# A change to a kernel

A Trainium2 kernel in raw Bass. Each change is traced through the code before it is run; then its result is given, and at the end why.

## The inputs

From the reference program:

~~~python
kernel_name = 'mk_adj_ffn_d2_adj_r2_249f7d'
~~~

The reference program's inputs, by name, type and shape:

~~~text
x: float32 [2048, 128]
adj: float32 [2048, 2048]
L0_gnn_gat_W: float32 [3, 128, 128]
L0_gnn_gat_a: float32 [3, 256, 1]
L0_gnn_edge_Wih: float32 [384, 128]
L0_gnn_edge_Whh: float32 [384, 128]
L0_gnn_edge_bih: float32 [384]
L0_gnn_edge_bhh: float32 [384]
L0_gnn_node_Wih: float32 [384, 128]
L0_gnn_node_Whh: float32 [384, 128]
L0_gnn_node_bih: float32 [384]
L0_gnn_node_bhh: float32 [384]
L0_ffn_W_fx: float32 [512, 128]
L0_ffn_b_fx: float32 [512]
L0_ffn_W_x: float32 [512, 128]
L0_ffn_b_x: float32 [512]
L0_ffn_W_slice: float32 [64, 64]
L0_ffn_b_slice: float32 [64]
L0_ffn_temperature: float32 [1, 8, 1, 1]
L0_ffn_hy_in_w: float32 [1168, 512]
L0_ffn_hy_conv_w: float32 [640, 3]
L0_ffn_hy_conv_b: float32 [640]
L0_ffn_hy_dt_bias: float32 [8]
L0_ffn_hy_A_log: float32 [8]
L0_ffn_hy_D: float32 [8]
L0_ffn_hy_fcD_w: float32 [8, 512]
L0_ffn_hy_norm_w: float32 [512]
L0_ffn_hy_out_w: float32 [512, 512]
L0_ffn_out_w: float32 [128, 512]
L0_ffn_out_b: float32 [128]
L1_gnn_H_v: float32 [128, 1]
L1_ffn_gamma: float32 [128]
L1_ffn_beta: float32 [128]
L1_ffn_Wr: float32 [128, 8]
L1_ffn_br: float32 [8]
L1_ffn_W1: float32 [8, 128, 256]
L1_ffn_b1: float32 [8, 256]
L1_ffn_W2: float32 [8, 256, 128]
L1_ffn_b2: float32 [8, 128]
~~~

## The kernel

This version passes the check below. Parts that the changes do not touch are left out, as marked.

~~~python
from contextlib import ExitStack
import numpy as np
import concourse.bass as bass
from concourse import mybir
ALU = mybir.AluOpType
ACT = mybir.ActivationFunctionType
AX = mybir.AxisListType
F32 = mybir.dt.float32
BF16 = mybir.dt.bfloat16
U8 = mybir.dt.uint8
P = 128
N = 2048
D = 128
NT = N // P
CH = 512
NC = N // CH
TC = CH // P
HEADS = 3
NS = 2 * HEADS
K = NT * HEADS
# ... lines 21 to 27 left out
G = 64
DI = 512
CB = DI // P
# ... lines 31 to 43 left out
def reached(eng, sem, value):
    if isinstance(value, int) and value <= 0:
        return
    eng.wait_ge(sem, value)
def graph_block(nc: bass.Bass, a: dict, out: bass.AP):
    ctx = ExitStack()
    with ctx:
        def sb(name, shape, dt=F32):
            return ctx.enter_context(nc.sbuf_tensor(name, shape, dt))
        def sem(name):
            return ctx.enter_context(nc.semaphore(name))
        ps = ctx.enter_context(nc.psum_tensor("ps", [P, 8, CH], F32))
        ident = sb("ident", [P, P])
        noteye = sb("noteye", [P, P])
        eps_col = sb("eps_col", [P, 1])
        table_in = sb("table_in", [P, 1])
        xr = sb("xr", [P, NT, D])
        hrow = sb("hrow", [P, NT, D])
        hT = sb("hT", [P, N])
        nsT = sb("nsT", [P, N])
        hW = sb("hW", [P, NT, HEADS * D])
        eb = sb("eb", [P, NS, N])
        arow = sb("arow", [P, 2, N])
        nb = sb("nb", [P, N])
        mneg = sb("mneg", [P, N], U8)
        ring = sb("ring", [P, RING, N])
        pat = sb("pat", [P, 2, N])
        esT = hrow[:, :, :].rearrange("p t d -> p (t d)")
        def cutter(area, size):
            at = [0]
            def piece(n):
                at[0] += n
                assert at[0] <= size, at
                return area[:, at[0] - n:at[0]]
            return piece
        st6 = sb("st6", [P, NT * 6])[:, :].rearrange("p (t s) -> p t s", t=NT)
        mv = sb("mv", [P, NT * 2])[:, :].rearrange("p (t s) -> p t s", t=NT)
        std = sb("std", [P, NT])[:, :]
        rstd = sb("rstd", [P, NT])[:, :]
        gatWT = sb("gatWT", [P, HEADS * D])[:, :]
        gatA = sb("gatA", [P, NS])[:, :].rearrange("p (s h) -> p s h", s=2)
        wa = sb("wa", [P, NS])[:, :]
        WT = [sb(f"WT{k}", [P, 3 * D])[:, :] for k in range(4)]
        gb = sb("gb", [P, 12])[:, :].rearrange("p (k g) -> p k g", k=4)
        gbs = sb("gbs", [P, 6])[:, :].rearrange("p (k g) -> p k g", k=2)
        diag = sb("diag", [P, NT])[:, :]
        mn = sb("mn", [P, RING])[:, :]
        den = sb("den", [P, RING])[:, :]
# ... lines 92 to 99 stand in the diff
        n_one = sb("n_one", [P, 1])
        any_neg = sb("any_neg", [1, 1], mybir.dt.int32)
        parts = ring[:, 4, 0:NT * 96].bitcast(BF16).rearrange(
            "p (v t q) -> p v t q", v=2, t=NT)
        sel = ring[:, 5, 0:NS * P].rearrange("p (q m) -> p q m", q=NS)
        piece5 = cutter(ring[:, 5, NS * P:N], N - NS * P)
        gatW = piece5(HEADS * D)
        uu = [piece5(NT * NS).rearrange("p (t q) -> p t q", t=NT) for _ in range(4)]
        gr, gz = ([pat[:, 1, (2 * u + k) * CH:(2 * u + k + 1) * CH] for u in range(2)] for k in range(2))
        gts = [[ring[:, slot, u * CH:(u + 1) * CH] for u in range(2)] for slot in (5, 2)]
        swT = eb[:, 0:CB, :]
        sw = [ring[:, t % 4, (t // 4) * CH:(t // 4 + 1) * CH] for t in range(8)]
        hWf = hW[:, :, :].rearrange("p t d -> p (t d)")
        cut_h = cutter(hWf, NT * HEADS * D)
        ZX = 2 * DI + 2 * G + 2 * SLOPES
        in_wT = cut_h(CB * ZX).rearrange("p (k n) -> p k n", k=CB)
        wx = cut_h(SLOPES * D).rearrange("p (h d) -> p h d", h=SLOPES)
        wsT = cut_h(G)
        outT = eb[:, 4, :].rearrange("p (k n) -> p k n", k=CB)
        cutf = cutter(eb[:, 5, :], N)
        fcDT = cutf(CB * SLOPES).rearrange("p (k h) -> p k h", k=CB)
        headsel = cutf(DI)[0:SLOPES, :].rearrange("p (m c) -> p m c", m=CB)
        d_head, skip8 = cutf(1)[0:SLOPES, :], cutf(G)[0:SLOPES, :]
        cut4 = cutter(ring[:, 4, :], N)
        wfxT, w_slice, b_slice = cut4(DI), cut4(DI), cut4(DI)
        outwT = cut4(CB * D).rearrange("p (m d) -> p m d", m=CB)
        cut5 = cutter(ring[:, 5, :], N)
# ... lines 127 to 130 left out
        b_parts = pat[:, 0, 2 * DI:2 * DI + 3 * DI // 2].bitcast(BF16).rearrange("p (n m) -> p n m", n=3)
        b_rest = [pat[:, 0, k * DI:(k + 1) * DI] for k in range(2)]
# ... lines 133 to 139 left out
        cutn = cutter(nb, N)
        outb = cutn(D)
# ... lines 142 to 144 left out
        hy = [ring[:, k, 2 * CH:4 * CH] for k in range(4)]
# ... lines 146 to 156 left out
        cutp = cutter(pat[:, 0, :], N)
# ... lines 158 to 160 left out
        val = pat[:, 1, 0:CB * D].rearrange("p (m d) -> p m d", m=CB)
        sbn = eb[:, 0, :]
        xrow = eb[:, 3, :].rearrange("p (t d) -> p t d", t=NT)
        hv_cols = nsT[:, 0:D]
        cute = cutter(nsT[:, D:N], N - D)
        wexp = [(cute(HID), cute(HC * D).rearrange("p (c d) -> p c d", c=HC)) for _ in range(2)]
        wr, hv, gamma, beta = cute(EXPERTS), cute(1), cute(1), cute(1)
        b1 = cute(EXPERTS * HC).rearrange("p (e c) -> p e c", e=EXPERTS)
        b2, br, prio = cute(D), cute(EXPERTS), cute(EXPERTS)
        hid = pat[:, :, 0:2 * CH].rearrange("p u (c n) -> p u c n", c=HC)
        cutr = cutter(nb, N)
        route, top, hot1, hot2, wfull = (cutr(NT * EXPERTS).rearrange("p (t e) -> p t e", t=NT) for _ in range(5))
        v1, v2, ky, ew, w1 = (cutr(NT) for _ in range(5))
        wT = eb[0:EXPERTS, 1, :]
        OUT_COUNT = 16 * NC
        ld_x = [sem(f"ld_x{q}") for q in range(NC)]
        ld_c, ld_gat, ld_gru = sem("ld_c"), sem("ld_gat"), sem("ld_gru")
        aT_in = [sem(f"aT_in{s}") for s in range(3)]
        dve_seq, u_sb = sem("dve_seq"), sem("u_sb")
        out_stored = sem("out_stored")
        ln_bn, ln_stats, ln_std, ln_rstd, ln_row, ln_tp, ln_hT = (
            sem("ln_" + s) for s in ("bn", "stats", "std", "rstd", "row", "tp", "hT"))
        aggregated = [0]
# ... lines 184 to 189 stand in the diff
            sem("gru_" + s) for s in ("mm", "r", "z", "t", "n", "out"))
        gbs_ok, gru_sum = sem("gbs_ok"), sem("gru_sum")
        row_in = [sem("row_in0"), sem("row_in1")]
        row_free, picked, s_ready, z_ready, p_ready = (
            sem(s) for s in ("row_free", "picked", "s_ready", "z_ready", "p_ready"))
        prep = sem("prep")
        e_copied, tp_ready, tp_out, mm_done, es_acc = (
            sem(s) for s in ("e_copied", "tp_ready", "tp_out", "mm_done", "es_acc"))
        rd_ok = sem("rd_ok")
        es_tp, es_T = sem("es_tp"), sem("es_T")
        x1_tp, x1_ok = sem("x1_tp"), sem("x1_ok")
        ld_slice, ld_hy = sem("ld_slice"), sem("ld_hy")
        hy_pe, hy_dve, hy_act = sem("hy_pe"), sem("hy_dve"), sem("hy_act")
        lg_mm, lg_max, lg_sub, lg_exp, lg_sum, sw_ok, sw_sum, sw_tp, sw_T, x2_mm, x2_ok, outb_ok = (
            sem(x) for x in ("lg_mm", "lg_max", "lg_sub", "lg_exp", "lg_sum", "sw_ok", "sw_sum", "sw_tp", "sw_T",
                             "x2_mm", "x2_ok", "outb_ok"))
        ones_ok, lg_total, b_rows_ok, pool_seq = sem("ones_ok"), sem("lg_total"), sem("b_rows_ok"), sem("pool_seq")
        ld_moe, ld_exp = sem("ld_moe"), [sem("ld_exp0"), sem("ld_exp1")]
        hv_ok, sc_mm, sc_ok = sem("hv_ok"), sem("sc_mm"), sem("sc_ok")
        row2_in = [sem(f"row2_in{u}") for u in range(2)]
        g_prod, g_mask, g_min, g_score, g_exp, g_tp, g_out, g_mm, g_den, x3_ok = (
            sem("g_" + x) for x in ("prod", "mask", "min", "score", "exp", "tp", "out", "mm", "den", "x3_ok"))
        r_mm, r_dlt, r_exp, r_w, r_tp, r_wT, b2_mm, b2_ok = (
            sem(x) for x in ("r_mm", "r_dlt", "r_exp", "r_w", "r_tp", "r_wT", "b2_mm", "b2_ok"))
        up_mm, gelu_ok, down_mm, acc_ok = sem("up_mm"), sem("gelu_ok"), sem("down_mm"), sem("acc_ok")
# ... lines 215 to 220 left out
        loop_waits = sem("loop_waits")
        def waited(eng):
            eng.sem_inc(loop_waits, 1)
        block = ctx.enter_context(nc.Block())
        @block.sync
        def _(sp):
            for q in range(NC):
                sp.dma_start(xr[:, q * TC:(q + 1) * TC, :],
                             a["x"][q * CH:(q + 1) * CH, :].rearrange("(t p) d -> p t d", p=P)).then_inc(ld_x[q], 16)
                if q == 0:
                    sp.dma_start(ident[:, :], a["ident"]).then_inc(ld_c, 16)
                    sp.dma_start(noteye[:, :], a["noteye"]).then_inc(ld_c, 16)
                if q == 1:
                    sp.dma_start(aT[0], a["adjT"][0:P, :]).then_inc(aT_in[0], 16)
                if q == 2:
                    sp.dma_start(gatWT, a["gat_WT"]).then_inc(ld_gat, 16)
                    sp.dma_start(gatA, a["gat_a"]).then_inc(ld_gat, 16)
            sp.dma_start(aT[1], a["adjT"][P:2 * P, :]).then_inc(aT_in[1], 16)
            sp.dma_start(gatW, a["gat_W"]).then_inc(ld_gat, 16)
            sp.dma_start(sel[0:96, :, :], a["sel"]).then_inc(ld_gat, 16)
            for j in range(NT):
                if j >= 3:
                    sp.wait_ge(aT_used, j - 2)
                    sp.wait_ge(masks_ok, j - 2)
                if j >= 2:
                    sp.dma_start(aT[j % 3], a["adjT"][j * P:(j + 1) * P, :]).then_inc(aT_in[j % 3], 16)
                if j == 2:
                    for k in range(4):
                        sp.dma_start(WT[k], a["gru_WT"][k]).then_inc(ld_gru, 16)
                    sp.dma_start(gb, a["gru_b"]).then_inc(ld_gru, 16)
                    sp.dma_start(diag, a["diag"]).then_inc(ld_gru, 16)
            def rows(t, u, i):
                reached(sp, p_ready, 3 * (t - 1))
                sp.dma_start(arow[:, u, :], a["adj_t"][t, :, :] if isinstance(t, int) else
# ... lines 255 to 260 stand in the diff
            sp.wait_ge(es_T, NT)
            for to, name in ((wx[0:64, :, :], "wx"), (wsT[0:64, :], "wsT"), (bx[0:64, :], "bx"), (bsl, "b_slice"),
                             (temp, "temp")):
                sp.dma_start(to, a[name]).then_inc(ld_slice, 16)
            for to, name in HY_LOADS:
                sp.dma_start(to, a[name]).then_inc(ld_hy, 16)
            def rows2(t, u, i):
                reached(sp, g_prod, t - 1)
                reached(sp, g_mask, t - 1)
                sp.dma_start(arow[:, u, :], a["adj_t"][t, :, :] if isinstance(t, int) else
                             a["adj_t"][bass.ds(t, 1), :, :].rearrange("a p n -> (a p) n")).then_inc(row2_in[u], 16)
            rows2(0, 0, 0)
            rows2(1, 1, 0)
            sp.wait_ge(x1_tp, NC)
            for to, name in MOE_LOADS:
                sp.dma_start(to, a[name]).then_inc(ld_moe, 16)
            def expert(e, u):
                reached(sp, down_mm, 4 * (e - 1))
                for to, name in ((wexp[u][0], "W1"), (wexp[u][1], "W2")):
                    src = a[name][e] if isinstance(e, int) else a[name][bass.ds(e, 1)].rearrange(
                        "a p n -> (a p) n" if name == "W1" else "a p c n -> (a p) c n")
                    sp.dma_start(to, src).then_inc(ld_exp[u], 16)
            expert(0, 0)
            expert(1, 1)
            with sp.Fori(1, NT // 2) as i:
                for u in range(2):
                    rows2(2 * i + u, u, i)
            with sp.Fori(1, EXPERTS // 2) as i:
                for u in range(2):
                    expert(2 * i + u, u)
            for q in range(NC):
                sp.wait_ge(acc_ok, NC * (EXPERTS - 1) + q + 1)
                sp.dma_start(out[q * CH:(q + 1) * CH, :].rearrange("(t p) d -> p t d", p=P),
                             xr[:, q * TC:(q + 1) * TC, :]).then_inc(out_stored, 16)
            sp.wait_ge(out_stored, 16 * NC)
        @block.scalar
        def _(act):
            def preload(function):
                act.activation(table_in[:, 0:1], eps_col[:, 0:1], function)
            def norm_std(n, q):
                cols = slice(q * TC, (q + 1) * TC)
                act.wait_ge(ln_stats, n * NC + q + 1)
                act.activation(std[:, cols], mv[:, cols, 1], ACT.Sqrt, bias=eps_col[:, 0:1]).then_inc(ln_std, 1)
            def norm_out(n, q, bank):
                act.wait_ge(ln_tp, n * NC + q + 1)
                scaled = {"scale": gamma, "bias": beta} if n == 3 else {}
                act.activation(hT[:, q * CH:(q + 1) * CH], ps[:, bank, :], ACT.Identity if n == 3 else ACT.Copy,
                               **scaled).then_inc(ln_hT, 1)
            def norm_T(n, banks):
                for q in range(NC):
                    norm_std(n, q)
                    norm_out(n, q, banks[q])
            for q in range(NC):
                norm_std(0, q)
                if q < 2:
# ... lines 316 to 330 stand in the diff
                reached(act, rd_ok, k - 5)
# ... lines 332 to 340 stand in the diff
                for q in range(NC):
                    u, c = q % 2, n * NC + q
                    b = GRU_BANK(q)
                    act.wait_ge(gru_mm, 4 * c + 1)
                    if q >= 2:
                        act.wait_ge(gru_out, c - 1)
                    act.activation(gr[u], ps[:, b, :], ACT.Sigmoid, bias=gbs[:, n, 0:1]).then_inc(gru_r, 1)
                    act.wait_ge(gru_mm, 4 * c + 2)
                    act.activation(gz[u], ps[:, b + 1, :], ACT.Sigmoid, bias=gbs[:, n, 1:2]).then_inc(gru_z, 1)
                    act.wait_ge(gru_t, c + 1)
                    act.activation(gt[u], gt[u], ACT.Tanh, bias=gb[:, 2 * n, 2:3]).then_inc(gru_n, 1)
                    if n == 0 and q in (0, 1):
                        exps(0, q + 1)
            exps(0, 0)
            gru(0)
            def evac(i, kk, first=False):
                k = 6 * i + kk
                for b in range(4):
                    if b == 0:
                        reached(act, mm_done, k - 1)
                    if first and kk == 1 and b == 0:
                        act.wait_ge(gru_out, NC)
                    act.wait_ge(tp_ready, 4 * k + b + 1)
                    act.activation(pat[:, kk % 2, b * CH:(b + 1) * CH], ps[:, b, :], ACT.Copy).then_inc(tp_out, 1)
            def es_out(t, u):
                act.wait_ge(es_tp, t + 1)
                waited(act)
                act.activation(esT[:, bass.ds(t * P, P)], ps[:, 6 + u, 0:P], ACT.Copy,
                               scale=1.0 / HEADS).then_inc(es_T, 1)
# ... lines 370 to 385 left out
            for q in range(NC):
                norm_out(1, q, (2, 3, 6, 7)[q])
                if q == 1:
                    act.wait_ge(pool_seq, 6)
                    for n in range(3):
                        act.activation(b_rows[32 * n:32 * n + 1, :], b_parts[32 * n:32 * n + 1, n, :],
                                       ACT.Copy).then_inc(b_rows_ok, 1)
            def sw_out(t):
                act.wait_ge(sw_tp, t + 1)
                act.activation(swT[:, :, t * P:(t + 1) * P], ps[:, t % 2, :].rearrange("p (m n) -> p m n", m=CB),
                               ACT.Copy).then_inc(sw_T, 1)
# ... lines 397 to 420 left out
            hyd("x_rows", act.activation(x2, ps[:, 4, :], ACT.Copy))
            preload(ACT.Sqrt)
            act.wait_ge(hy_pe, HY_PE["power"])
            hyd("rms_std", act.activation(rms, ps[:, 2, 0:G], ACT.Sqrt, scale=1.0 / DI, bias=eps_col[:, 0:1]))
            act.wait_ge(hy_pe, HY_PE["value"])
            hyd("value", act.activation(val, ps[:, 4, :].rearrange("p (m d) -> p m d", m=CB), ACT.Copy))
            def scores_out(g):
                act.wait_ge(sc_mm, g + 1)
                act.activation(sbn[:, g * CH:(g + 1) * CH], ps[:, g, :], ACT.Copy, scale=-1.0).then_inc(sc_ok, 1)
# ... lines 430 to 437 left out
            def g_exps(i, kk):
# ... lines 439 to 441 left out
                act.activation(ring[:, kk % 4, :], ring[:, kk % 4, :], ACT.Exp, bias=mn[:, kk % 4:kk % 4 + 1], scale=-1.0,
                               accum_out=den[:, kk % 4:kk % 4 + 1]).then_inc(g_exp, 1)
            def g_evac(i, kk):
                k = 4 * i + kk
                for b in range(4):
# ... lines 447 to 449 left out
                    act.activation(pat[:, kk % 2, b * CH:(b + 1) * CH], ps[:, b, :], ACT.Copy).then_inc(g_out, 1)
# ... lines 451 to 483 left out
            def router_T(g):
                act.wait_ge(r_tp, g + 1)
                act.activation(wT[:, g * CH:(g + 1) * CH], ps[0:EXPERTS, 6 + g % 2, :], ACT.Copy).then_inc(r_wT, 1)
# ... lines 487 to 498 left out
        def _(dve):
# ... lines 500 to 511 left out
            def finish(n, q):
                cols = slice(q * TC, (q + 1) * TC)
                dve.wait_ge(ln_std, n * NC + q + 1)
                dve.reciprocal(rstd[:, cols], std[:, cols]).then_inc(ln_rstd, 1)
# ... lines 516 to 521 left out
            def without_diagonal(j):
                dve.wait_ge(aT_in[j % 3], 16 * (j // 3 + 1))
                blk = aT[j % 3][:, j * P:(j + 1) * P]
                dve.tensor_tensor(blk, blk, noteye[:, :], ALU.mult).then_inc(aT_diag, 1)
            dve.memset(eps_col[:, :], EPS)
            link(dve.memset(parts, 0.0))
# ... lines 528 to 534 left out
                    finish(0, q - 1)
                if q == 2:
                    dve.wait_ge(ld_c, 32)
                    without_diagonal(0)
            dve.memset(n_one[:, :], 1.0)
            dve.memset(ones16[:, :], 1.0)
            link(dve.memset(b_rows, 0.0))
            dve.wait_ge(wa_mm, 1)
            dve.tensor_copy(wa, ps[:, 4, 0:NS]).then_inc(wa_sb, 1)
            swap = (slice(HEADS, NS), slice(0, HEADS))
            def part(c, src):
                dve.tensor_copy(parts[:, 0, :, 32 * c:32 * c + NS], src)
                dve.tensor_copy(parts[:, 1, :, 32 * c:32 * c + HEADS], src[:, :, swap[0]])
                return dve.tensor_copy(parts[:, 1, :, 32 * c + HEADS:32 * c + NS], src[:, :, swap[1]])
            def split():
                dve.wait_ge(u_mm, 1)
                dve.tensor_copy(uu[0], ps[:, 5, 0:NT * NS].rearrange("p (t q) -> p t q", t=NT)).then_inc(u_sb, 1)
                dve.wait_ge(u_sb, 1)
                link(part(0, uu[0]))
                link(dve.tensor_tensor(uu[1], uu[0], parts[:, 0, :, 0:NS], ALU.subtract))
                link(part(1, uu[1]))
                link(dve.tensor_tensor(uu[2], uu[1], parts[:, 0, :, 32:32 + NS], ALU.subtract))
                part(2, uu[2]).then_inc(parts_ok, 1)
# ... lines 558 to 565 stand in the diff
                dve.wait_ge(aT_diag, j + 1)
                masks_of(j)
                if j == 0:
                    without_diagonal(2)
                    split()
                elif j + 2 < NT:
                    without_diagonal(j + 2)
# ... lines 573 to 581 stand in the diff
                leaky(q)
            dve.wait_ge(ld_gru, 96)
            dve.tensor_tensor(gbs, gb[:, 0:4:2, :], gb[:, 1:4:2, :], ALU.add).then_inc(gbs_ok, 1)
            def gru_start(n, q):
                gt, u, c, b = gts[n], q % 2, n * NC + q, GRU_BANK(q)
                dve.wait_ge(gru_r, c + 1)
                dve.wait_ge(gru_mm, 4 * c + 3)
                link(dve.scalar_tensor_tensor(gt[u], ps[:, b + 2, :], gb[:, 2 * n + 1, 2:3], gr[u],
                                              ALU.add, ALU.mult))
                dve.wait_ge(gru_mm, 4 * c + 4)
                dve.tensor_tensor(gt[u], gt[u], ps[:, b + 3, :], ALU.add).then_inc(gru_t, 1)
            def gru_end(n, q):
                gt, u, c = gts[n], q % 2, n * NC + q
                cols = slice(q * CH, (q + 1) * CH)
                dve.wait_ge(gru_n, c + 1)
                dve.wait_ge(gru_z, c + 1)
                link(dve.tensor_tensor(gr[u], hT[:, cols], gt[u], ALU.subtract))
                link(dve.tensor_tensor(gr[u], gr[u], gz[u], ALU.mult))
                if n == 0:
                    dve.tensor_tensor(nsT[:, cols], gr[u], gt[u], ALU.add).then_inc(gru_out, 1)
                else:
                    dve.wait_ge(gru_sum, q + 1)
                    dve.tensor_tensor(nsT[:, cols], nsT[:, cols], gr[u], ALU.add).then_inc(gru_out, 1)
            def tile_prep(i, u, negatives):
                t = 2 * i + u
                dve.wait_ge(row_in[u], 16 * (i + 1))
                blk = arow[:, u, bass.ds(t * P, P)]
                dve.tensor_tensor(blk, blk, noteye[:, :], ALU.mult).then_inc(row_free, 1)
                dve.wait_ge(row_free, t + 1)
                if negatives:
                    dve.tensor_scalar(mneg[:, :], arow[:, u, :], 0.0, None, ALU.is_lt)
                dve.tensor_scalar(nb[:, :], arow[:, u, :], 0.0, NEG, ALU.is_equal, ALU.mult).then_inc(prep, 1)
                dve.wait_ge(prep, t + 1)
            def score(i, kk, negatives):
                h, s, k = kk % 3, kk % RING, 6 * i + kk
                reached(dve, tp_ready, 4 * (k - 5))
                if negatives:
                    dve.tensor_copy(ring[:, s, :], eb[:, h, :]).then_inc(e_copied, 1)
                    dve.wait_ge(e_copied, k + 1)
                    waited(dve)
                    dve.copy_predicated(ring[:, s, :], mneg[:, :], eb[:, HEADS + h, :]).then_inc(picked, 1)
                    dve.wait_ge(picked, k + 1)
                waited(dve)
                dve.tensor_tensor_reduce(ring[:, s, :], ring[:, s, :] if negatives else eb[:, h, :], nb[:, :], 1.0, FAR,
                                         ALU.add, ALU.min, mn[:, s:s + 1]).then_inc(s_ready, 1)
            def combine(i, kk):
# ... lines 628 to 633 left out
                o = ps[:, 4 + kk % 2, 0:D]
                if h == 0:
                    reached(dve, es_tp, 2 * i + u - 1)
                    dve.tensor_scalar(esb[:, u, :], o, rden[:, s:s + 1], None, ALU.mult).then_inc(es_acc, 1)
                else:
                    dve.wait_ge(es_acc, k)
                    dve.scalar_tensor_tensor(esb[:, u, :], o, rden[:, s:s + 1], esb[:, u, :],
                                             ALU.mult, ALU.add).then_inc(es_acc, 1)
            def steps(i, negatives, first=False):
                for kk in range(6):
                    if not (first and kk < 5):
                        if kk % 3 == 0:
                            tile_prep(i, kk // 3, negatives)
                        score(i, kk, negatives)
                    if not (first and kk < 4):
                        combine(i, kk - 4)
            def attention(negatives):
                tile_prep(0, 0, negatives)
                for kk in range(3):
                    score(0, kk, negatives)
                for q in range(NC + 1):
                    if q < NC:
                        gru_start(0, q)
# ... lines 657 to 663 stand in the diff
                        score(0, 4, negatives)
                dve.wait_ge(gru_out, NC)
                steps(0, negatives, first=True)
                with dve.Fori(1, NT // 2) as i:
                    steps(i, negatives)
                for kk in range(2, 6):
# ... lines 670 to 676 stand in the diff
                dve.wait_ge(eb_ok, NS)
                attention(True)
            count[0] = before
            with dve.Else():
                attention(False)
            def hyd(name, ins):
                ins.then_inc(hy_dve, 1)
                dve.wait_ge(hy_dve, HY_DVE[name])
            def first_residual(q):
                dve.wait_ge(x1_tp, q + 1)
                for t in chunk(q):
                    dve.scalar_tensor_tensor(xr[:, t, :], ps[:, GRU_BANK(q) + 3, (t % TC) * P:(t % TC + 1) * P],
                                             diag[:, t:t + 1], xr[:, t, :], ALU.mult, ALU.add).then_inc(x1_ok, 1)
                dve.wait_ge(x1_ok, (q + 1) * TC)
                for t in chunk(q):
                    stats(t)
                aggregate(1, chunk(q))
            by_head = lambda v: v.rearrange("p (h g) -> p h g", h=SLOPES)
            spread = lambda v: v.unsqueeze(2).broadcast_to([P, SLOPES, G])
            for q in range(NC):
                if q >= 1:
                    gru_end(1, q - 1)
# ... lines 699 to 710 left out
            dve.tensor_tensor(by_head(b_slice), by_head(ps[:, 1, :]),
                              bsl.unsqueeze(1).broadcast_to([P, SLOPES, G]), ALU.add).then_inc(hy_dve, 1)
# ... lines 713 to 719 left out
            for t in range(NT + 2):
# ... lines 721 to 724 left out
                if t >= 2:
                    dve.wait_ge(lg_exp, t - 1)
                    dve.tensor_reduce(rs8[(t - 2) % 4], by_head(sw[(t - 2) % 8]), AX.X, ALU.add).then_inc(lg_total, 1)
# ... lines 728 to 742 left out
            hyd("snorm_eps", dve.tensor_scalar(rsn, snorm, 1e-5, None, ALU.add))
# ... lines 744 to 746 left out
            halves = ((slice(0, 64), slice(0, 64)), (slice(64, 128), slice(64, 128)))
# ... lines 748 to 753 left out
            for n, (r, g) in enumerate(halves):
                hyd(f"tok{n}", dve.tensor_tensor(tokT[r, :, :], tps[r, :, g], tokb[r, :, :], ALU.add))
            dve.wait_ge(hy_pe, HY_PE["bcdt"])
            hyd("dt_in", dve.tensor_tensor(dt_s[0], ps[:, 3, 0:SLOPES], dtb, ALU.add))
# ... lines 758 to 761 left out
            hyd("dt", dve.scalar_tensor_tensor(dt_s[4], dt_s[0], 0.0, dt_s[3], ALU.max, ALU.add))
# ... lines 763 to 769 left out
            hyd("conv01", dve.tensor_tensor(cva, cva, cvt, ALU.add))
            hyd("conv2", dve.tensor_tensor(cvt, xp[:, :, 2:G + 2], tap(2), ALU.mult))
            hyd("conv012", dve.tensor_tensor(cva, cva, cvt, ALU.add))
            hyd("conv_b", dve.tensor_tensor(cva, cva, cb.unsqueeze(2).broadcast_to([P, 6, G]), ALU.add))
# ... lines 774 to 781 left out
            hyd("skip8", dve.tensor_scalar(skip8, ps[0:SLOPES, 7, CB * G:(CB + 1) * G], d_head, None, ALU.add))
# ... lines 783 to 787 left out
            cols = lambda v: v.unsqueeze(2).broadcast_to([P, CB, G])
            hyd("skip", dve.tensor_tensor(y1, skp, xs[:, 0:CB, 1:G + 1], ALU.mult))
            dve.wait_ge(hy_pe, HY_PE["y"])
            hyd("y", dve.tensor_tensor(y1, ps[:, 6, 0:CB * G].rearrange("p (k g) -> p k g", k=CB), y1, ALU.add))
# ... lines 792 to 796 left out
            hyd("ynw", dve.tensor_tensor(y1, y1, cols(nwcol), ALU.mult))
# ... lines 798 to 802 left out
            dve.tensor_copy(hv_cols, hv.broadcast_to([P, D])).then_inc(hv_ok, 1)
            for q in range(NC):
# ... lines 805 to 808 left out
                dve.tensor_tensor(rows_, ps[:, q % 4, :].rearrange("p (t d) -> p t d", t=TC), rows_,
                                  ALU.add).then_inc(x2_ok, 1)
# ... lines 811 to 818 left out
            for g in range(NC):
                cols = slice(g * CH, (g + 1) * CH)
                dve.wait_ge(sc_ok, g + 1)
                ins = dve.tensor_tensor(ring[:, 0, cols], arow[:, 0, cols], sbn[:, cols], ALU.mult)
            ins.then_inc(g_prod, 1)
            def g_scores(i, kk):
# ... lines 825 to 832 left out
                dve.tensor_tensor_reduce(ring[:, s, :], ring[:, s, :], nb[:, :], 1.0, FAR, ALU.add, ALU.min,
# ... lines 834 to 836 left out
            def g_combine(i, kk):
# ... lines 838 to 846 left out
                dve.scalar_tensor_tensor(x, ps[:, 4 + kk % 2, 0:D], rden[:, s:s + 1], x,
                                         ALU.mult, ALU.add).then_inc(x3_ok, 1)
# ... lines 849 to 877 left out
            link(dve.tensor_tensor(route, ps[:, 4, 0:NT * EXPERTS].rearrange("p (t e) -> p t e", t=NT), by_expert(br), ALU.add))
            for v, hot in ((v1, hot1), (v2, hot2)):
# ... lines 880 to 884 left out
                if hot is hot1:
                    link(dve.scalar_tensor_tensor(route, hot, -FAR, route, ALU.mult, ALU.add))
            dve.tensor_tensor(v2, v2, v1, ALU.subtract).then_inc(r_dlt, 1)
            dve.wait_ge(r_exp, 1)
            link(dve.tensor_scalar(w1, ew, 1.0, None, ALU.add))
# ... lines 890 to 893 left out
            dve.tensor_tensor(wfull, hot1, hot2, ALU.add).then_inc(r_w, 1)
            def add_b2(g):
# ... lines 896 to 898 left out
                dve.tensor_tensor(rows_, ps[:, 6 + g % 2, :].rearrange("p (t d) -> p t d", t=TC), rows_,
                                  ALU.add).then_inc(b2_ok, 1)
            def add_expert(i, v):
                for q in range(NC):
                    st = 8 * i + 4 * v + q
                    dve.wait_ge(down_mm, st + 1)
                    for j in range(TC):
                        t = q * TC + j
                        w = wfull[:, t, 2 * i + v:2 * i + v + 1] if isinstance(i, int) else wfull[:, t, bass.ds(2 * i + v, 1)]
                        ins = dve.scalar_tensor_tensor(xr[:, t, :], ps[:, 4 + q % 2, j * P:(j + 1) * P], w, xr[:, t, :],
                                                       ALU.mult, ALU.add)
# ... lines 910 to 925 left out
        def _(pool):
# ... lines 927 to 941 left out
            for q in range(NC):
                cols = slice(q * CH, (q + 1) * CH)
                pool.wait_ge(gru_n, NC + q + 1)
                pool.tensor_tensor(nsT[:, cols], nsT[:, cols], gts[1][q % 2], ALU.add).then_inc(gru_sum, 1)
# ... lines 946 to 960 left out
            def slice_sum(t):
# ... lines 962 to 964 left out
                else:
                    pool.wait_ge(sw_sum, t)
                    pool.tensor_tensor(swsum, swsum, sw[t % 8], ALU.add).then_inc(sw_sum, 1)
# ... lines 968 to 976 left out
            pool.tensor_tensor(xr[:, :, :], xr[:, :, :], outb.unsqueeze(1).broadcast_to([P, NT, D]),
                               ALU.add).then_inc(outb_ok, 1)
# ... lines 979 to 992 left out
        def _(pe):
# ... lines 994 to 1001 left out
            pe.wait_ge(ld_c, 32)
            def neighbour_sums(j):
                pe.wait_ge(aT_diag, j + 1)
                pe.wait_ge(ln_row, j + 1)
                for g in range(NC):
                    cols = slice(g * CH, (g + 1) * CH)
                    ins = pe.matmul(ps[:, g, :], hrow[:, j, :], aT[j % 3][:, cols],
                                    start=(j == 0), stop=(j == NT - 1))
                ins.then_inc(aT_used, 1)
            norm_turn(0, 0, 4)
            norm_turn(0, 1, 5)
            neighbour_sums(0)
            norm_turn(0, 2, 6)
            norm_turn(0, 3, 7)
            pe.wait_ge(ld_gat, 32)
            pe.wait_ge(ln_hT, 1)
            for h in range(HEADS):
                ins = pe.matmul(ps[:, 4, h:NS:HEADS], gatWT[:, h * D:(h + 1) * D], gatA[:, :, h], start=True, stop=True)
            ins.then_inc(wa_mm, 1)
            pe.wait_ge(wa_sb, 1)
            pe.wait_ge(ln_hT, NC)
            for t in range(NT):
                ins = pe.matmul(ps[:, 5, t * NS:(t + 1) * NS], hT[:, t * P:(t + 1) * P], wa, start=True, stop=True)
            ins.then_inc(u_mm, 1)
            neighbour_sums(1)
            for j in range(2, NT + 2):
                if j < NT:
                    neighbour_sums(j)
                if j >= 2:
                    m = j - 2
                    pe.wait_ge(masks_ok, m + 1)
                    if m == 0:
# ... lines 1034 to 1061 stand in the diff
                    b = GRU_BANK(q)
                    c = n * NC + q
# ... lines 1064 to 1073 stand in the diff
                        pe.wait_ge(gru_z, c - 1)
                        pe.wait_ge(gru_t, c - 1)
                    for gate in range(2):
                        w = slice(gate * D, (gate + 1) * D)
                        pe.matmul(ps[:, b + gate, :], WT[2 * n][:, w], srcT[:, cols], start=True, stop=False)
                        pe.matmul(ps[:, b + gate, :], WT[2 * n + 1][:, w], hT[:, cols],
                                  start=False, stop=True).then_inc(gru_mm, 1)
                    w = slice(2 * D, 3 * D)
                    pe.matmul(ps[:, b + 2, :], WT[2 * n + 1][:, w], hT[:, cols], start=True, stop=True).then_inc(gru_mm, 1)
                    if n == 1 and q >= 2:
                        pe.wait_ge(x1_ok, (q - 1) * TC)
                    pe.matmul(ps[:, b + 3, :], WT[2 * n][:, w], srcT[:, cols], start=True, stop=True).then_inc(gru_mm, 1)
                    if n == 1 and q >= 1:
                        if q == NC - 1:
                            slice_weights()
                        rows_turn(q - 1)
            def rows_turn(q):
                pe.wait_ge(gru_out, NC + q + 1)
                for t in range(q * TC, (q + 1) * TC):
                    ins = pe.transpose(ps[:, GRU_BANK(q) + 3, (t % TC) * P:(t % TC + 1) * P],
                                       nsT[:, t * P:(t + 1) * P], ident[:, :])
                ins.then_inc(x1_tp, 1)
            def slice_weights():
# ... lines 1097 to 1105 left out
            gru(0, nsT)
# ... lines 1107 to 1116 left out
            def attend(i, kk):
# ... lines 1118 to 1120 left out
                for j in range(NT):
                    ins = pe.matmul(ps[:, 4 + kk % 2, 0:D], pat[:, kk % 2, j * P:(j + 1) * P],
                                    hW[:, j, h * D:(h + 1) * D], start=(j == 0), stop=(j == NT - 1))
# ... lines 1124 to 1148 left out
            def logits(t):
# ... lines 1150 to 1158 left out
                pe.matmul(ps[:, LOGIT_BANKS[t % 3], :], hT[:, t * P:(t + 1) * P], w_slice, start=False, stop=True).then_inc(lg_mm, 1)
# ... lines 1160 to 1235 left out
            def node_scores(g):
                pe.wait_ge(hv_ok, 1)
                pe.wait_ge(ln_hT, 2 * NC + g + 1)
                pe.matmul(ps[:, g, :], hv_cols, hT[:, g * CH:(g + 1) * CH], start=True, stop=True).then_inc(sc_mm, 1)
# ... lines 1240 to 1264 left out
            def g_attend(i, kk):
# ... lines 1266 to 1268 left out
                for j in range(NT):
                    ins = pe.matmul(ps[:, 4 + kk % 2, 0:D], pat[:, kk % 2, j * P:(j + 1) * P], hrow[:, j, :],
# ... lines 1271 to 1285 left out
            def router_logits(q):
                pe.wait_ge(ln_hT, 3 * NC + q + 1)
                for t in range(q * TC, (q + 1) * TC):
                    ins = pe.matmul(ps[:, 4, t * EXPERTS:(t + 1) * EXPERTS], hT[:, t * P:(t + 1) * P], wr,
# ... lines 1290 to 1303 left out
            def up(i, v, q, first=False):
# ... lines 1305 to 1307 left out
                for c in range(HC):
                    if not (first and st < 2):
                        pe.wait_ge(gelu_ok, HC * (st - 2) + c + 1)
                    pe.matmul(ps[:, 2 * (q % 2) + c, :], wexp[v][0][:, c * P:(c + 1) * P], hT[:, q * CH:(q + 1) * CH],
# ... lines 1312 to 1359 left out
def lay_out(inputs):
# ... lines 1361 to 1363 left out
    T = lambda w: c(w.T)
    o = {"x": c(i["x"]), "adjT": c(adj.T), "adj_t": c(adj.reshape(NT, P, N)),
# ... lines 1366 to 1368 left out
    o["noteye"] = np.ones((P, P), np.float32)
    np.fill_diagonal(o["noteye"], 0)
    sel = np.zeros((96, NS, P), np.float32)
    for q in range(NS):
        sel[q::32, q, :] = 1
    o["sel"] = sel
    W = i["L0_gnn_gat_W"]
    o["gat_WT"] = c(W.transpose(2, 0, 1).reshape(D, HEADS * D))
    o["gat_W"] = c(W.transpose(1, 0, 2).reshape(D, HEADS * D))
    o["gat_a"] = c(i["L0_gnn_gat_a"].reshape(HEADS, 2, D).transpose(2, 1, 0))
    gru = ("L0_gnn_edge_", "L0_gnn_node_")
    o["gru_WT"] = c(np.stack([i[g + w].T for g in gru for w in ("Wih", "Whh")]))
    o["gru_b"] = c(np.stack([i[g + b].reshape(3, D) for g in gru for b in ("bih", "bhh")]).transpose(2, 0, 1))
    f = "L0_ffn_"
    across = lambda v, n: c(np.broadcast_to(v, (n,) + v.shape))
    cols = lambda v: c(v.reshape(-1, P).T)
    o["wx"] = c(i[f + "W_x"].reshape(SLOPES, 64, D).transpose(1, 0, 2))
# ... lines 1386 to 1392 left out
    o["bfx"] = cols(i[f + "b_fx"])
# ... lines 1394 to 1413 left out
    o["nwcol"] = cols(i[f + "hy_norm_w"])
# ... lines 1415 to 1424 left out
    o["W2"] = c(i[e + "W2"].reshape(EXPERTS, HC, P, D).transpose(0, 2, 1, 3))
    return o
def kernel(**inputs):
# ... lines 1428 to 1434 left out
    out = nc.dram_tensor("out_0", (N, D), F32, kind="ExternalOutput").ap()
# ... lines 1436 to 1438 left out
~~~

## The check

Each version is built for the chip and then run in the instruction-level simulator with its race detector on. The run must end, and the outputs must be finite and agree with the reference within bounds. A version can fail by a data race, a semaphore race, a deadlock, NaN or inf, wrong values, a read of memory that it has not written, or a refusal by the build. The simulator fills memory that was never written with NaN and refuses most reads of bytes that still belong to an earlier tile.

## Change 1, to the kernel above

~~~diff
--- before.py
+++ after.py
@@ -92,8 +92,8 @@
         rden = sb("rden", [P, RING])[:, :]
         esb = sb("esb", [P, 2 * D])[:, :].rearrange("p (u d) -> p u d", u=2)
         aT = [ring[:, s, :] for s in range(3)]
-        masks = hW[:, :, :].rearrange("p t n -> p (t n)").bitcast(BF16).rearrange(
-            "p (u s n) -> p u s n", u=3, s=2)
+        masks = pat[:, :, :].rearrange("p u n -> p (u n)").bitcast(BF16).rearrange(
+            "p (u n) -> p u n", u=4)
         mres = ring[:, 3, :]
         n_neg = sb("n_neg", [P, NT])
         n_neg1 = sb("n_neg1", [P, 1])
@@ -184,6 +184,9 @@
         wa_mm, wa_sb, u_mm, parts_ok = sem("wa_mm"), sem("wa_sb"), sem("u_mm"), sem("parts_ok")
         hw_mm, hw_sb = sem("hw_mm"), sem("hw_sb")
         aT_diag, neg_mm, neg_ok = sem("aT_diag"), sem("neg_mm"), sem("neg_ok")
+        neg_in = [sem(f"neg_in{u}") for u in range(3)]
+        neg_diag, neg_masks, neg_used, sums_ok = sem("neg_diag"), sem("neg_masks"), sem("neg_used"), sem("sums_ok")
+        minus_mm, minus_sb = sem("minus_mm"), sem("minus_sb")
         masks_ok, aT_used, masks_used, ns_sb, mres_sb = sem("masks_ok"), sem("aT_used"), sem("masks_used"), sem("ns_sb"), sem("mres_sb")
         bc_mm, bc_sb, eb_ok = sem("bc_mm"), sem("bc_sb"), sem("eb_ok")
         gru_mm, gru_r, gru_z, gru_t, gru_n, gru_out = (
@@ -255,6 +258,16 @@
                              a["adj_t"][bass.ds(t, 1), :, :].rearrange("a p n -> (a p) n")).then_inc(row_in[u], 16)
             rows(0, 0, 0)
             rows(1, 1, 0)
+            sp.wait_ge(neg_ok, 2)
+            negative = sp.value_load(any_neg[0:1, 0:1], min_val=0, max_val=N * N)
+            with sp.If(negative > 0):
+                for j in range(NT):
+                    if j == 0:
+                        sp.wait_ge(aT_used, NT)
+                        sp.wait_ge(masks_ok, NT)
+                    if j >= 3:
+                        sp.wait_ge(neg_masks, j - 2)
+                    sp.dma_start(aT[j % 3], a["adjT"][j * P:(j + 1) * P, :]).then_inc(neg_in[j % 3], 16)
             with sp.Fori(1, NT // 2) as i:
                 for u in range(2):
                     rows(2 * i + u, u, i)
@@ -316,15 +329,29 @@
                     norm_out(0, q, 4 + q)
             norm_out(0, 2, 6)
             norm_out(0, 3, 7)
+            def hw_out(j):
+                act.wait_ge(hw_mm, j + 1)
+                act.activation(hW[:, j, :], ps[:, 1 + j % 3, 0:HEADS * D], ACT.Copy).then_inc(hw_sb, 1)
             act.wait_ge(aT_used, NT)
-            act.wait_ge(masks_used, NT)
+            for g in range(NC):
+                act.activation(nsT[:, g * CH:(g + 1) * CH], ps[:, g, :], ACT.Copy).then_inc(ns_sb, 1)
+            for j in range(NT // 2):
+                hw_out(j)
+            act.wait_ge(sums_ok, 1)
             for g in range(NC):
                 act.activation(mres[0:96, g * CH:(g + 1) * CH], ps[0:96, 4 + g, :], ACT.Copy).then_inc(mres_sb, 1)
-                act.activation(nsT[:, g * CH:(g + 1) * CH], ps[:, g, :], ACT.Copy).then_inc(ns_sb, 1)
-            for n in range(NS * NC):
-                act.wait_ge(bc_mm, n + 1)
-                act.activation(eb[:, n // NC, (n % NC) * CH:(n % NC + 1) * CH], ps[:, n % 4, :], ACT.Copy,
-                               scale=-1.0).then_inc(bc_sb, 1)
+            for j in range(NT // 2, NT):
+                hw_out(j)
+            def broadcast_out(q, g, mm, out_sb, n):
+                act.wait_ge(mm, n + 1)
+                act.activation(eb[:, q, g * CH:(g + 1) * CH], ps[:, g, :], ACT.Copy, scale=-1.0).then_inc(out_sb, 1)
+            for n in range(HEADS * NC):
+                broadcast_out(n // NC, n % NC, bc_mm, bc_sb, n)
+            act.wait_ge(neg_ok, 2)
+            negative = act.value_load(any_neg[0:1, 0:1], min_val=0, max_val=N * N)
+            with act.If(negative > 0):
+                for n in range(HEADS * NC):
+                    broadcast_out(HEADS + n // NC, n % NC, minus_mm, minus_sb, n)
             def exps(i, kk):
                 kk, i = (kk, i) if kk < 6 else (kk - 6, i + 1)
                 k, s = 6 * i + kk, kk % RING
@@ -332,9 +359,6 @@
                 act.wait_ge(s_ready, k + 1)
                 act.activation(ring[:, s, :], ring[:, s, :], ACT.Exp, bias=mn[:, s:s + 1], scale=-1.0,
                                accum_out=den[:, s:s + 1]).then_inc(z_ready, 1)
-            for j in range(NT):
-                act.wait_ge(hw_mm, j + 1)
-                act.activation(hW[:, j, :], ps[:, 4 + j % 2, 0:HEADS * D], ACT.Copy).then_inc(hw_sb, 1)
             def gru(n):
                 act.wait_ge(gbs_ok, 1)
                 gt = gts[n]
@@ -558,8 +582,8 @@
             def masks_of(j):
                 if j >= 3:
                     dve.wait_ge(masks_used, j - 2)
-                dve.tensor_scalar(masks[:, j % 3, 0, :], aT[j % 3], 0.0, None, ALU.is_gt)
-                dve.tensor_scalar(masks[:, j % 3, 1, :], aT[j % 3], 0.0, 0.0, ALU.is_lt, ALU.add,
+                dve.tensor_scalar(masks[:, j % 3, :], aT[j % 3], 0.0, None, ALU.is_gt)
+                dve.tensor_scalar(masks[:, 3, :], aT[j % 3], 0.0, 0.0, ALU.is_lt, ALU.add,
                                   accum_out=n_neg[:, j:j + 1]).then_inc(masks_ok, 1)
             without_diagonal(1)
             for j in range(NT):
@@ -573,9 +597,25 @@
             dve.wait_ge(masks_ok, NT)
             dve.tensor_reduce(n_neg1[:, :], n_neg[:, :], AX.X, ALU.add).then_inc(neg_ok, 1)
             dve.wait_ge(neg_mm, 1)
-            dve.tensor_copy(any_neg[:, :], ps[0:1, 6, 0:1]).then_inc(neg_ok, 1)
+            dve.tensor_copy(any_neg[:, :], ps[0:1, 0, 0:1]).then_inc(neg_ok, 1)
+            dve.wait_ge(neg_ok, 2)
+            negative = dve.value_load(any_neg[0:1, 0:1], min_val=0, max_val=N * N)
+            with dve.If(negative > 0):
+                for j in range(NT):
+                    dve.wait_ge(neg_in[j % 3], 16 * (j // 3 + 1))
+                    blk = aT[j % 3][:, j * P:(j + 1) * P]
+                    dve.tensor_tensor(blk, blk, noteye[:, :], ALU.mult).then_inc(neg_diag, 1)
+                    dve.wait_ge(neg_diag, j + 1)
+                    if j < 3:
+                        dve.wait_ge(masks_used, NT)
+                    else:
+                        dve.wait_ge(neg_used, j - 2)
+                    dve.tensor_scalar(masks[:, j % 3, :], aT[j % 3], 0.0, None, ALU.is_lt).then_inc(neg_masks, 1)
             def leaky(q):
-                dve.wait_ge(bc_sb, NC * (q + 1))
+                if q < HEADS:
+                    dve.wait_ge(bc_sb, NC * (q + 1))
+                else:
+                    dve.wait_ge(minus_sb, NC * (q - HEADS + 1))
                 dve.scalar_tensor_tensor(eb[:, q, :], eb[:, q, :], GAT_ALPHA, eb[:, q, :],
                                          ALU.mult, ALU.min).then_inc(eb_ok, 1)
             for q in range(HEADS):
@@ -657,7 +697,7 @@
                     if q >= 1:
                         gru_end(0, q - 1)
                     if q == 1:
-                        dve.wait_ge(bc_sb, NS * NC)
+                        dve.wait_ge(bc_sb, HEADS * NC)
                         tile_prep(0, 1, negatives)
                         score(0, 3, negatives)
                     if q == 2:
@@ -670,7 +710,6 @@
                     combine(NT // 2 - 1, kk)
             dve.wait_ge(eb_ok, HEADS)
             before = count[0]
-            negative = dve.value_load(any_neg[0:1, 0:1], min_val=0, max_val=N * N)
             with dve.If(negative > 0):
                 for q in range(HEADS, NS):
                     leaky(q)
@@ -1034,28 +1073,54 @@
                         pe.wait_ge(parts_ok, 1)
                     for g in range(NC):
                         cols = slice(g * CH, (g + 1) * CH)
-                        pe.matmul(ps[0:96, 4 + g, :], parts[:, 0, m, :], masks[:, m % 3, 0, cols],
-                                  start=(m == 0), stop=False)
-                        ins = pe.matmul(ps[0:96, 4 + g, :], parts[:, 1, m, :], masks[:, m % 3, 1, cols],
+                        ins = pe.matmul(ps[0:96, 4 + g, :], parts[:, 0, m, :], masks[:, m % 3, cols],
+                                        start=(m == 0), stop=(m == NT - 1))
+                    ins.then_inc(masks_used, 1)
+            def h_w(j):
+                if j < 3:
+                    pe.wait_ge(ns_sb, j + 2)
+                else:
+                    pe.wait_ge(hw_sb, j - 2)
+                pe.matmul(ps[:, 1 + j % 3, 0:HEADS * D], hT[:, j * P:(j + 1) * P], gatW,
+                          start=True, stop=True).then_inc(hw_mm, 1)
+            def broadcast(q, g, mm):
+                pe.matmul(ps[:, g, :], sel[0:96, q, :], mres[0:96, g * CH:(g + 1) * CH],
+                          start=True, stop=True).then_inc(mm, 1)
+            pe.wait_ge(ns_sb, 1)
+            pe.wait_ge(neg_ok, 1)
+            pe.matmul(ps[0:1, 0, 0:1], n_neg1[:, :], n_one[:, :], start=True, stop=True).then_inc(neg_mm, 1)
+            pe.wait_ge(ld_gat, 64)
+            for j in range(NT // 2):
+                h_w(j)
+            pe.wait_ge(neg_ok, 2)
+            negative = pe.value_load(any_neg[0:1, 0:1], min_val=0, max_val=N * N)
+            with pe.If(negative > 0):
+                for m in range(NT):
+                    pe.wait_ge(neg_masks, m + 1)
+                    for g in range(NC):
+                        ins = pe.matmul(ps[0:96, 4 + g, :], parts[:, 1, m, :], masks[:, m % 3, g * CH:(g + 1) * CH],
                                         start=False, stop=(m == NT - 1))
-                    ins.then_inc(masks_used, 1)
-            for n in range(NS * NC):
-                g = n % NC
+                    ins.then_inc(neg_used, 1)
+                pe.wait_ge(neg_used, NT)
+            pe.wait_ge(masks_used, NT)
+            pe.sem_inc(sums_ok, 1)
+            for j in range(NT // 2, NT):
+                h_w(j)
+            pe.wait_ge(hw_sb, NT)
+            for n in range(HEADS * NC):
                 if n < NC:
-                    pe.wait_ge(ld_gat, 64)
-                    pe.wait_ge(mres_sb, g + 1)
-                    pe.wait_ge(ns_sb, g + 1)
+                    pe.wait_ge(mres_sb, n + 1)
                 else:
                     pe.wait_ge(bc_sb, n - 3)
-                pe.matmul(ps[:, n % 4, :], sel[0:96, n // NC, :], mres[0:96, g * CH:(g + 1) * CH],
-                          start=True, stop=True).then_inc(bc_mm, 1)
-            pe.wait_ge(neg_ok, 1)
-            pe.matmul(ps[0:1, 6, 0:1], n_neg1[:, :], n_one[:, :], start=True, stop=True).then_inc(neg_mm, 1)
-            for j in range(NT):
-                if j >= 2:
-                    pe.wait_ge(hw_sb, j - 1)
-                pe.matmul(ps[:, 4 + j % 2, 0:HEADS * D], hT[:, j * P:(j + 1) * P], gatW,
-                          start=True, stop=True).then_inc(hw_mm, 1)
+                broadcast(n // NC, n % NC, bc_mm)
+            with pe.If(negative > 0):
+                for n in range(HEADS * NC):
+                    if n < NC:
+                        pe.wait_ge(bc_sb, HEADS * NC - NC + n + 1)
+                    else:
+                        pe.wait_ge(minus_sb, n - 3)
+                    broadcast(HEADS + n // NC, n % NC, minus_mm)
+                pe.wait_ge(minus_sb, HEADS * NC)
             def gru(n, srcT):
                 for q in range(NC):
                     cols = slice(q * CH, (q + 1) * CH)
@@ -1064,10 +1129,7 @@
                     if n == 0:
                         if q == 0:
                             pe.wait_ge(ld_gru, 96)
-                            pe.wait_ge(bc_sb, NS * NC)
-                        if q == 1:
-                            pe.wait_ge(hw_sb, NT)
-                            pe.wait_ge(neg_ok, 2)
+                            pe.wait_ge(bc_sb, HEADS * NC)
                     if n == 1 and q == 0:
                         pe.wait_ge(es_T, NT)
                     if q >= 2:
~~~

### Trace

1. Hunks in order.
- `masks` moves from `hW` (3 x 2 slots) to `pat` (4 bf16 slots of N).
- New semaphores: neg_in0..2, neg_diag, neg_masks, neg_used, sums_ok, minus_mm, minus_sb.
- SP: waits `neg_ok` 2, loads `any_neg`, and under If reloads aT (ring 0..2).
- ACT: banks 0-3 to nsT, `hw_out` on banks 1-3, mres from banks 4-7, 12 plus-side broadcasts, and 12 minus ones under If. The old hW loop is gone.
- DVE: `masks_of` uses slots j%3 and 3, `any_neg` comes from bank 0, and there is a new If and a split `leaky`. The q==1 wait becomes 12, and the old value_load is removed.
- PE: positive sums only, then count, h_w 0..7, If negative sums, `sums_ok`, h_w 8..15, broadcasts, If minus broadcasts. The gru waits change.

2. Does the new view fit? `pat` holds 2 x 2048 fp32 = 16 KiB a partition, or 8192 bf16, which is 4 x 2048 exactly. Printed users of `pat[:, 1]` are gr/gz, first written after `gru_mm`. PE issues that after waiting for `masks_used` NT and, if taken, `neg_used` NT. ACT's first `pat[:, 0]` write waits for `tp_ready`, later still. Pool lines 927-941 are left out, so nothing is concluded about them.

3. Positive masks. j=0,1,2 fill slots 0,1,2; j=3 waits `masks_used` 1, so PE has read slot 0; j=15 waits 13, which covers m=12 in slot 0. PE at m waits `masks_ok` m+1, whose increment sits on the later of the two DVE operations, as the `part` copies also rely on their last one.

4. Slot 3 is written by every `masks_of`. Is the write at j+1 ordered with the one at j? Its `aT_diag` wait is for j+2, met by an operation issued before `masks_of(j)`, and `masks_used` j-1 covers only older blocks. No semaphore orders the pair. Both are VectorE writes, nobody reads slot 3, and the Trainium skill's PSUM page calls the VectorE queue strict FIFO. Its VectorE page shows stale same-engine reads, which is read-after-write; here no read exists. The values cannot matter, since `n_neg[:, j:j+1]` is a different column each time. A detector that demands a wait for same-engine write-after-write would object; the printed lines do not settle that, so it remains a modest risk.

5. Early nsT evacuation. ACT waits `aT_used` NT, incremented by the g=3 matmul of j=15, so banks 0-3 are complete. PE may still write banks 4-7, which are different banks. PE waits `ns_sb` 1 before the count matmul in bank 0; h_w(0), (1), (2) wait 2, 3, 4 for banks 1, 2, 3. These also give gru its nsT order.

6. Count: DVE's reduce raises `neg_ok` to 1, PE's matmul raises `neg_mm`, and DVE copies bank 0 and raises `neg_ok` to 2. PE waits 2 before anything else enters bank 0. `n_one` was set earlier on DVE and is covered by `neg_ok` 1. All four readers of `any_neg` wait 2. Only DVE increments, and the second increment needs `neg_mm`, so neither wait is ambiguous.

7. h_w by hand: h_w(3) reuses bank 1 and waits `hw_sb` 1, from hw_out(0). h_w(7) waits 5, h_w(8) waits 6, h_w(15) waits 13. Width 384 fp32 fits a bank. `ld_gat` 64 matches four loads, so gatW and sel are present. Could ACT and PE stall each other at the middle? ACT finishes hw_out 0..7 and waits `sums_ok`; PE issues h_w 0..7 without it, then raises it. No cycle there. hW no longer holds masks, so hw_out cannot damage them.

8. Negative pass. SP's j=0 waits `aT_used` 16 and `masks_ok` 16, so all old readers of ring 0..2 are finished. Load 3 waits `neg_masks` 1; load 15 waits 13. `neg_in` counts 16*(j//3+1) are unambiguous, because load j+3 follows DVE's mask j. DVE waits `neg_diag` j+1 before reading the block. Slots: j<3 waits `masks_used` 16, j=3 waits `neg_used` 1, j=15 waits 13. PE waits `neg_masks` m+1. SP's two row loads need no wait, and the rest of SP follows the If without feeding it.

9. Does accumulation survive `stop` followed by `start=False`? Banks 4-7 get start at m=0, and nothing else touches them before the negative sums. The skill's PSUM page says last_mm has no effect on the bits, so on the chip the later products add. `parts[:, 1]` lives in ring 4, which score(0,4) overwrites only much later.

10. `pe.sem_inc(sums_ok, 1)` is a sequencer increment, which alone would not signal completion of matmuls. The line ahead, `pe.wait_ge(masks_used, NT)`, plus `neg_used` NT in the branch, waits on increments attached to the matmuls. ACT's reads of banks 4-7 are therefore ordered.

11. Broadcasts. PE waits `hw_sb` 16, so banks 1-3 are drained; n=0..3 wait `mres_sb` 1..4, n=4 waits `bc_sb` 1, n=11 waits 8. Minus: n=0 waits `bc_sb` 9, which is bank 0's last drain (n=8); n=3 waits 12; n=4 waits `minus_sb` 1. ACT's order matches, and it never needs `s_ready` before the minus part.

12. Removed waits at gru: `hw_sb` NT and `neg_ok` 2 now precede the broadcasts. `bc_sb` 12, and `minus_sb` 12 in the branch, drain banks 0-3; `mres_sb` 4 drains banks 4-7. sel and gatW in ring 5, overwritten by gt, are finished with by then. Ring 3 (mres) is overwritten by score(0,3) after `bc_sb` 12. In the negative case, attention(True) waits `eb_ok` NS, hence `minus_sb` 12. leaky(3..5) wait 4, 8, 12. ring 0..2 scores follow `eb_ok`, which goes back through mres to `aT_used`. In the negative branch DVE's own `neg_masks` pass consumes the reload first; attention then follows leaky(5), whose `minus_sb` goes back through `sums_ok` to `neg_used`.

13. Untaken branches: neg_in, neg_diag, neg_masks, neg_used, minus_mm and minus_sb are waited on only under the same `negative > 0`; `sums_ok` is raised on both paths. Nine more semaphores are few, though the total cannot be formed.

14. Weighing: no broken order, count or value was found. The riskiest new access is the early read of banks 4-7 and reuse of bank 0, closed by `pe.wait_ge(masks_used, NT)` and `pe.wait_ge(neg_ok, 2)`. What remains is the unsynchronised write-after-write on slot 3, and the hidden Pool lines. The forecast is a pass.

Verdict before the run: it passes the check (chance of passing: 77 in 100).

### Result

The version failed with a data race.

~~~text
RaceCondition: Single-core race (core 0)
WRITE(pat) without proper synchronization with prior op WRITE(pat) which is DVE instruction #77, but this WRITE is only synchronized with DVE instructions through #72.
Prior Instruction I-1575 : DVE TensorScalarPtr out=[dt.bfloat16@pat_set+6144:[[8192, 128], [1, 2048]], dt.float32@n_neg_set+1:[[16, 128], [1, 1]]] in=[dt.float32@ring_set+2048:[[12288, 128], [1, 2048]], 0, 0] op0=AluOpType.is_lt reverse0=False op1=AluOpType.add reverse1=False apply_transpose=False is_tensor_scalar_addr=False is_scalar_tensor_tensor=False is_tensor_tensor_scan=False negate_second_output=False  update:S[masks_ok]++1
Current Instruction I-1580 : DVE TensorScalarPtr out=[dt.bfloat16@pat_set+6144:[[8192, 128], [1, 2048]], dt.float32@n_neg_set+2:[[16, 128], [1, 1]]] in=[dt.float32@ring_set+4096:[[12288, 128], [1, 2048]], 0, 0] op0=AluOpType.is_lt reverse0=False op1=AluOpType.add reverse1=False apply_transpose=False is_tensor_scalar_addr=False is_scalar_tensor_tensor=False is_tensor_tensor_scan=False negate_second_output=False  update:S[masks_ok]++1
~~~

## Trying a fix

Step 4 found this fault. The message pairs DVE instruction #77 (I-1575, j=1, `n_neg_set+1`) with I-1580 (j=2, `n_neg_set+2`), both at `pat_set+6144`, slot 3; the current write is synchronized only through #72. The repair is to supply a wait on `masks_ok` j.

~~~diff
--- before.py
+++ after.py
@@ -584,4 +584,5 @@
                     dve.wait_ge(masks_used, j - 2)
                 dve.tensor_scalar(masks[:, j % 3, :], aT[j % 3], 0.0, None, ALU.is_gt)
+                reached(dve, masks_ok, j)
                 dve.tensor_scalar(masks[:, 3, :], aT[j % 3], 0.0, 0.0, ALU.is_lt, ALU.add,
                                   accum_out=n_neg[:, j:j + 1]).then_inc(masks_ok, 1)
~~~

After `masks_of(j-1)`, `masks_ok` is exactly j, and only VectorE raises it, so the wait for j orders every slot-3 write behind the one before. `reached` skips j=0. No deadlock arises, since the awaited operation precedes the wait in the same queue. The remaining risk is a second fault in the reordered PE and ACT passes, the branch registers or the left-out Pool lines; the printed counts hold. Chance of passing: 85 in 100.

The patched version passed the check.

The run confirms that no race remains on slot 3 and that no second fault showed; the patched version was not run on a chip. The printed lines do not show whether the run took the `negative > 0` branches, so it may not have tested their new passes. The patch cures the fault with real order between neighbouring writes, though the pair j=0 and 1 already had it. The same wait at the head of `masks_of` would also serve.

## Why change 1 failed

The rule is this: two writes of the same bytes on VectorE need a wait on a completed increment, or an explicit drain, that covers the earlier write. Issue order does not meet it.

Before the change the `is_lt` mask rotated through `masks[:, j % 3, 1, :]`, and the wait for `masks_used` j-2 guarded each reuse. One fixed slot is rewritten on every step, but that wait covers the writes only up to block j-3 and so leaves out the one just before; for j below 3 `masks_of` does not wait on `masks_used` at all.

By the printed lines a chip would compute the same values without the added wait: the slot has no reader, the counts go to different `n_neg` columns, and the next owner of those bytes comes after `masks_ok` reaches 16. Chip result not run.

The trace in hindsight. Step 4 went wrong. It found the write and the missing wait, then closed on "strict FIFO" and "here no read exists", and called the objection "a modest risk" that the lines "do not settle". It left open whether a detector that works on completed waits would accept queue order. The Trainium skill's VectorE page warns that the drain between operations does not make a same-engine read-after-write safe. That measurement is no evidence about write-after-write, and FIFO issue is not the completed wait that the check asks for.

Step 4 also said, without excepting any j, that no semaphore orders the pair. That is false for 0 to 1, where the `u_sb` wait in `split()` does. Running j=0, 1, 2 would have located the reported pair. Step 2 named only gr/gz as the printed users of `pat[:, 1]`; `val`, `hid` and the `pat[:, kk % 2]` writes use it too, but they come later, so its conclusion about the printed users stands. Step 14 carried the fault as a leftover and named other accesses as the riskiest, and its statement that no broken order was found is false. The patched version passed with that one wait added, so the check found nothing wrong in the accesses that step 14 ranked higher.

To carry over. When a rotating scratch buffer that VectorE writes collapses to one slot, even one nobody reads, find for each rewrite a wait or an explicit drain that covers the immediately preceding write. The race detector flags two writes of the same bytes on VectorE when no wait or explicit drain covers the earlier one, whatever the queue order or the use of the data.
